# A change to a kernel

A Trainium2 kernel in raw Bass for eight cores. Each change is traced through the code before it is run; then its result is given, and at the end why.

## The inputs

The reference program's inputs, by name, type and shape, before any split over the cores:

~~~text
L0_attn_u: float32 [8, 1024, 512]
L0_attn_in_w: float32 [512, 1536]
L0_attn_in_b: float32 [1536]
L0_attn_short_w: float32 [1536, 3]
L0_attn_short_b: float32 [1536]
L0_attn_mlp_w1: float32 [3, 64]
L0_attn_mlp_b1: float32 [64]
L0_attn_mlp_w2: float32 [64, 64]
L0_attn_mlp_b2: float32 [64]
L0_attn_mlp_w3: float32 [64, 64]
L0_attn_mlp_b3: float32 [64]
L0_attn_mlp_wo: float32 [64, 512]
L0_attn_freq: float32 [1, 64]
L0_attn_filt_bias: float32 [512]
L0_attn_out_w: float32 [512, 512]
L0_attn_out_b: float32 [512]
L0_ffn_router_w: float32 [16, 512]
L0_ffn_router_b: float32 [16]
L0_ffn_w1: float32 [2048, 512]
L0_ffn_b1: float32 [2048]
L0_ffn_w2: float32 [512, 2048]
L0_ffn_b2: float32 [512]
~~~

## The kernel

This version passes the check below. Parts that the changes do not touch are left out, as marked.

~~~python
from contextlib import ExitStack
import numpy as np
import concourse.bass as bass
from concourse import mybir
F32 = mybir.dt.float32
F16 = mybir.dt.float16
ALU = mybir.AluOpType
ACT = mybir.ActivationFunctionType
AX_X = mybir.AxisListType.X
P = 128
NCORES, L, D = 8, 1024, 512
NI, FILT = 3 * D, 64
KD = D // P
NG = D // P
NJ = NI // P
NT = L // P
HF = 512
NCH, NTT = L // HF, HF // P
HID, NE, TOPK = 2048, 16, 4
EPS = 1e-5
NHALF, W = 2, D // 2
GH = NG // NHALF
NPOS = 8
NPAIR = NPOS // 2
FREQ = (0, 2, 4, 6, 1, 3, 5, 7)
# ... lines 26 to 32 stand in the diff
    with ctx:
        def sb(name, offset, shape, dt):
            return nc.alloc_sbuf_tensor_at(name, shape, dt, offset=offset)
        def sem(name):
            return ctx.enter_context(nc.semaphore(name))
        def wait(eng, s, n):
            if n > 0:
                eng.wait_ge(s, n)
        K = 1024
        XS = 384
        XT = XS + 16 * K
        INW = XT + 16 * K
        R56 = INW + 24 * K
        FM = R56 + 24 * K + 64
        IM = FM + 12800
        KH = IM + 12800
        X0 = KH + 34 * K
        KS = X0 + 16 * K
# ... lines 51 to 66 left out
        x0 = sb("x0", X0, [P, NG, L], F32)
# ... lines 68 to 81 left out
        t_m = sb("t_m", IM, [P, 10, W], F32)
        prod_even, prod_odd, prod_1 = ([sb(f"{n}_{k}", at + 4 * K * k, [P, 2, 2, W], F32) for k in range(2)]
                                       for n, at in (("prod_even", VX), ("prod_odd", VX + 8 * K), ("prod_1", X0 + 8 * K)))
        y32 = [sb(f"y32_{i}", KS + 4 * K * i, [P, 2, 2, W], F32) for i in range(2)]
        y_at = (R56, ZHL)
        yh = [sb(f"yh{h}", y_at[h], [P, NPOS, 2, W], F16) for h in range(NHALF)]
        yl = [sb(f"yl{h}", y_at[h] + 8 * K, [P, NPOS, 2, W], F16) for h in range(NHALF)]
        iv = [sb(f"iv{h}", (Z32, KS)[h], [P, NPOS, 2, GH, P], F32) for h in range(NHALF)]
        e_t = sb("e_t", XS, [P, 12, W], F32)
# ... lines 91 to 102 stand in the diff
        ht_lo = [sb(f"ht_lo{m}", X0 + 8 * K * m + 4 * K, [P, KD, HF], F16) for m in range(NCH)]
        NHB = 4
        hid_hi = [sb(f"hid_hi{i}", KS + 2 * K * i, [P, HF], F16) for i in range(NHB)]
        hid_lo = [sb(f"hid_lo{i}", KS + 2 * K * i + K, [P, HF], F16) for i in range(NHB)]
        xn2 = [sb(f"xn2_{i}", KS + 8 * K + 2 * K * i, [P, D], F32) for i in range(2)]
        relu = [sb(f"relu{i}", (KS + 12 * K, XS + 12 * K)[i], [P, HF], F32) for i in range(2)]
        rw_f = sb("rw_f", KS + 14 * K, [P, KD, NE], F32)
# ... lines 110 to 123 stand in the diff
        up_last = [sb(f"up_last{i}", XT + 4 * K * i, [P, L], F32) for i in range(2)]
        assert small <= 224 * K, small
        consts = tables["consts"]
        cuts = np.cumsum((0, P, NJ, 3 * NJ, NJ, 4))
        ident, in_b, short_w, short_b, mlp_v = (consts[:, i:j] for i, j in zip(cuts[:-1], cuts[1:]))
# ... lines 129 to 141 stand in the diff
        inw_in = [sem(f"inw_in{k}") for k in range(KD)]
        eps_d, pad0, tabs = sem("eps_d"), sem("pad0"), sem("tabs")
        st_d, ag_d, sd_d, rs_d, nm_d, xn_d, go = (sem(n) for n in ("st_d", "ag_d", "sd_d", "rs_d", "nm_d", "xn_d", "go"))
        xt_t, xt_h, xt_l = sem("xt_t"), sem("xt_h"), sem("xt_l")
        sw_set = sem("sw_set")
        inw_s, inw_h, inw_l = sem("inw_s"), sem("inw_h"), sem("inw_l")
        f_mm, f_dve, f_sin, k_mm, k_tap, k_fb = (sem(n) for n in ("f_mm", "f_dve", "f_sin", "k_mm", "k_tap", "k_fb"))
        up_mm, up_ev, cv_1, cv_2, vx_p, vx_t, xs_ev = (sem(n) for n in ("up_mm", "up_ev", "cv_1", "cv_2", "vx_p", "vx_t",
                                                                      "xs_ev"))
        bf_d, bf_p = sem("bf_d"), sem("bf_p")
# ... lines 152 to 171 stand in the diff
            return up[s] if s in (2, 3) else up[s % 2]
        def prod(i):
            return prod_1 if i == 1 else (prod_even, prod_odd)[i % 2]
        def up_bank(s):
            return 0 if s == NJ - 1 else 2 + 2 * (s % 2)
# ... lines 177 to 212 stand in the diff
        def tile_at(what, e):
            t, rest = divmod(e - PLAN[what], 2)
            return t if 0 <= t < NTT and not rest else None
        block = ctx.enter_context(nc.Block())
        @block.sync
        def _(sp):
            for t in range(NT):
                sp.dma_start(x_sb[:, t, :], a["x"][t * P:(t + 1) * P, :]).then_inc(x_in[t], 16)
            for k in range(KD):
                sp.dma_start(inw_f[:, k, :], a["in_w"][k * P:(k + 1) * P, :]).then_inc(inw_in[k], 16)
            sp.dma_start(decay[:, :, :], a["decay"].rearrange("(j p) c -> p j c", p=P)).then_inc(decay_in, 16)
            sp.dma_start(fwd_hi[:, :, :], a["fwd_hi"]).then_inc(fwd_in, 16)
# ... lines 225 to 257 stand in the diff
                sp.wait_ge(o_d, (m * NE + NE - 1) * NTT + t + 1)
                sp.dma_start(out[n * P:(n + 1) * P, :], xres[:, n, :]).then_inc(o_st, 16)
            sp.wait_ge(o_st, 16 * NT)
        @block.tensor
        def _(pe):
            mm = nc.tensor.matmul
            def mm3(o, s, m, start, stop):
                mm(o, s[0], m[0], start=start, stop=False)
                mm(o, s[0], m[1], start=False, stop=False)
                return mm(o, s[1], m[0], start=False, stop=stop)
            def filter_layer(n):
                if n:
                    pe.wait_ge(f_sin, n)
                for c in range(2):
                    cs = slice(FILT * c, FILT * (c + 1))
                    if n == 0:
                        last = mm(bank(6)[cs, :], fw1[:, :], zt[:, c * HF:(c + 1) * HF], start=True, stop=True)
                    else:
                        last = mm(bank(6)[cs, :], (fw2, fw3)[n - 1][cs, :], f_h[cs, :], start=True, stop=True)
                last.then_inc(f_mm, 1)
            def transpose_x(t):
# ... lines 279 to 284 left out
                for k in range(KD):
                    last = nc.tensor.transpose(bank(X_BANK[t])[:, k * P:(k + 1) * P], xn[t % 4][:, k * P:(k + 1) * P],
                                               ident[:, :])
                last.then_inc(xt_t, 1)
            def project_part(s, k, halves=range(2)):
                j, b = ORDER[s], up_bank(s)
                js = slice(j * P, (j + 1) * P)
                for c in halves:
                    cs = slice(c * HF, (c + 1) * HF)
                    last = mm3(bank(b + c), (inw_hi[:, k, js], inw_lo[:, k, js]), (xt_hi[:, k, cs], xt_lo[:, k, cs]),
# ... lines 295 to 310 left out
            def transpose_vx(h, r):
# ... lines 312 to 316 left out
                for j in range(4):
                    for g in range(GH):
                        at = pair_bank(r) * HF + j * W + g * P
                        last = nc.tensor.transpose(ps[:, at:at + P],
                                                   vx[:, GH * h + g, (4 * r + j) * P:(4 * r + j + 1) * P], ident[:, :])
                last.then_inc(vx_t, 1)
            def forward(n):
# ... lines 324 to 326 left out
                if n < 2 * NPAIR + 2:
                    wait(pe, k_ev, n - 1)
                else:
                    pe.wait_ge(pt_d, n - 2 * NPAIR - 1)
# ... lines 331 to 340 left out
                for i in range(2):
                    pos = 2 * p + i
                    for ri in range(2):
                        o = bank(pair_bank(n) + i)[:, ri * W:(ri + 1) * W]
                        for src in range(2):
                            at = ((0, 1), (2, 3))[ri][src] if pos == 0 else 1 + 3 * pos + ((0, 1), (1, 2))[ri][src]
                            last = mm3(o, (fwd_hi[:, at, :], fwd_lo[:, at, :]),
                                       (z_hi[:, pos, src, :], z_lo[:, pos, src, :]), src == 0, src == 1)
                last.then_inc(fw_mm, 1)
            def inverse(i):
                h, c, gi = i // 4, i // 2 % 2, i % 2
                pe.wait_ge(y_l, NPAIR * h + 2 * c + 2)
                pe.wait_ge(y_h, NPAIR * h + 2 * c + 2)
                wait(pe, iv_ev, i - 1)
                if i == 0:
                    pe.wait_ge(up_ev, NJ - 1)
                b = 2 + 2 * (i % 2)
                cs = slice(gi * P, (gi + 1) * P)
                for k in range(4):
# ... lines 360 to 366 stand in the diff
                last.then_inc(iv_mm, 1)
            pe.wait_ge(filt_in, 16 * 3)
            filter_layer(0)
# ... lines 370 to 414 left out
            for n in range(3 * NPAIR + 2, 4 * NPAIR):
                forward(n)
            pe.wait_ge(inv_in, 32)
            inverse(0)
            for i in range(1, 5):
                inverse(i)
# ... lines 421 to 435 stand in the diff
                n = m * NTT + t
                pe.wait_ge(xn_2, n + 1)
                if b == B_XT:
                    wait(pe, ht_h, n)
                    wait(pe, ht_l, n)
                    pe.wait_ge(x1_d, NT)
                else:
                    pe.wait_ge(x1_d, t + 1)
                for k in range(KD):
                    last = nc.tensor.transpose(bank(b)[:, k * P:(k + 1) * P], xn2[t % 2][:, k * P:(k + 1) * P],
                                               ident[:, :])
                last.then_inc(ht_t, 1)
            def route(m):
                pe.wait_ge(ht_h, (m + 1) * NTT)
                pe.wait_ge(ht_l, (m + 1) * NTT)
                for t in range(NTT):
                    ts = slice(t * P, (t + 1) * P)
                    for k in range(KD):
                        last = mm3(bank(B_RO[m])[:, t * NE:(t + 1) * NE], (ht_hi[m][:, k, ts], ht_lo[m][:, k, ts]),
                                   (rw_hi[:, k, :], rw_lo[:, k, :]), k == 0, k == KD - 1)
                last.then_inc(ro_mm, 1)
            def mlp_in(n, first=0, end=NTT):
                m, e = divmod(n, NE)
# ... lines 459 to 465 stand in the diff
                    pe.wait_ge(ht_h, m * NTT + end)
                    pe.wait_ge(ht_l, m * NTT + end)
                for k in range(KD):
                    last = mm3(bank(B_HID[n % 3])[:, ts], (w1_hi[:, k, es], w1_lo[:, k, es]),
                               (ht_hi[m][:, k, ts], ht_lo[m][:, k, ts]), k == 0, k == KD - 1)
                if end == NTT:
                    last.then_inc(f1, 1)
            def mlp_out(n):
                e = n % NE
# ... lines 475 to 481 stand in the diff
                i = n % NHB
                for t in range(NTT):
                    ts = slice(t * P, (t + 1) * P)
                    wait(pe, o_d, (n - 1) * NTT + t + 1 if n else 0)
                    mm3(bank(B_ACC + t), (hid_hi[i][:, ts], hid_lo[i][:, ts]), (w2_hi[:, e, :], w2_lo[:, e, :]),
                        True, True).then_inc(f2, 1)
            pe.wait_ge(iv_ev, 2 * NG)
            pe.wait_ge(up_ev, NJ)
# ... lines 490 to 514 stand in the diff
            out_chunk(1, range(NG - 1, NG))
            mlp_in(0, 0, 2)
            for t in range(2, NTT):
# ... lines 518 to 536 left out
        def _(act):
            fn = nc.scalar.activation
# ... lines 539 to 542 left out
            def norm_x(t):
                act.wait_ge(nm_d, t // 4 + 1)
                wait(act, xt_t, t - 3)
                fn(xn[t % 4][:, :], x_sb[:, t, :], ACT.Identity, bias=tables["shift"][:, t:t + 1],
                   scale=tables["rstd"][:, t:t + 1]).then_inc(xn_d, 1)
# ... lines 548 to 557 left out
            def evacuate(s):
                j = ORDER[s]
                src = bank(up_bank(s), 2)
                act.wait_ge(up_mm, s + 1)
                if s < NJ - 1:
                    if s >= 4:
                        act.wait_ge(cv_2, s - 3 if s < 6 else s - 1)
                    fn(up_of(s)[:, :], src, ACT.Identity, bias=in_b[:, j:j + 1], scale=1.0 / SW)
                else:
                    act.wait_ge(up_mm, NJ)
                    for k in range(2):
                        fn(up_last[k][:, :], src, ACT.Identity, bias=tap_bias[k][:, j:j + 1],
                           scale=tap_scale[k][:, j:j + 1])
                g = j % NG
                if j < NG:
                    act.wait_ge(k_tap, NT)
                    if g == NG // 2:
                        act.wait_ge(py_d, 2)
                    acc = x0[:, g, :]
                else:
                    wait(act, vx_p, g - 1)
                    acc = (acc_x1, acc_v)[j // NG - 1][g % 2][:, :]
                fn(acc, src, ACT.Identity, bias=t1_bias[:, j:j + 1], scale=t1_scale[:, j:j + 1]).then_inc(up_ev, 1)
# ... lines 581 to 586 left out
            def split_z(tr, odd):
                act.wait_ge(bf_d, ND * tr + (ND - 3 if odd else ND))
                wait(act, fw_mm, NPAIR * (tr - 1) + 2 + 2 * odd if tr else 0)
                ps_ = slice(4 * odd, 4 * odd + 4)
                fn(z_hi[:, ps_, :, :], z32[:, ps_, :, :], ACT.Copy).then_inc((z_he, z_ho)[odd], 1)
            def take_k(n):
                h, p = divmod(n, NPAIR)
                act.wait_ge(fw_mm, n + 1)
                if n == NPAIR - 1:
                    act.wait_ge(cv_2, 4)
# ... lines 597 to 599 left out
            def split_y(i):
                h, p = divmod(i, NPAIR)
                act.wait_ge(py_d, i + 1)
                if i == 0:
                    act.wait_ge(vx_p, NG)
                if h:
                    act.wait_ge(fw_mm, 3 * NPAIR + p + 1)
                fn(yh[h][:, 2 * p:2 * p + 2, :, :], y32[i % 2][:, :, :, :], ACT.Copy).then_inc(y_h, 1)
            def take_iv(i):
                h, c, gi = i // 4, i // 2 % 2, i % 2
                act.wait_ge(iv_mm, i + 1)
                if h == 0:
                    act.wait_ge(z_le, 4)
                    act.wait_ge(z_lo_, 4)
                else:
# ... lines 615 to 627 stand in the diff
                act.wait_ge(w_in[at], 16 * turn)
                fn(staged(i), staged(i), ACT.Copy, scale=SW).then_inc(w_s, 1)
                act.wait_ge(w_s, i + 1)
                fn(piece_parts(i)[0], staged(i), ACT.Copy).then_inc(w_h, 1)
# ... lines 632 to 635 left out
            act.dma_start(b1[:, :], a["b1"]).then_inc(b1_in, 16)
# ... lines 637 to 657 left out
            act.wait_ge(inw_l, KD)
# ... lines 659 to 690 left out
            evacuate(10)
            split_y(4)
            take_iv(0)
            split_y(5)
            take_iv(1)
            split_y(6)
            take_iv(2)
# ... lines 698 to 715 stand in the diff
                    .then_inc(ht_h, 1)
            def hidden(n):
                act.wait_ge(f1, n + 1)
                wait(act, h_l, n - 1)
                fn(relu[n % 2][:, :], bank(B_HID[n % 3]), ACT.Relu, bias=b1[:, n % NE:n % NE + 1]).then_inc(h_r, 1)
                act.wait_ge(h_r, n + 1)
                wait(act, f2, (n - NHB + 1) * NTT)
                fn(hid_hi[n % NHB][:, :], relu[n % 2][:, :], ACT.Copy).then_inc(h_h, 1)
            act.wait_ge(sm_in, 16 * 3)
            fn(rw_hi[:, :, :], rw_f[:, :, :], ACT.Copy, scale=SW).then_inc(rw_h, 1)
# ... lines 726 to 750 left out
        def _(dve):
            v = nc.vector
            tt, stt = v.tensor_tensor, v.scalar_tensor_tensor
# ... lines 754 to 818 left out
            def butterfly(tr, between=None):
                at = ND * tr
# ... lines 821 to 825 left out
                ends = t_m[:, 6:10, :].rearrange("p (r s) w -> p s r w", r=2)
                at_2, at_6 = FREQ.index(2), FREQ.index(6)
                f73 = slice(FREQ.index(7), FREQ.index(1), -2)
                def done(inst):
                    inst.then_inc(bf_d, 1)
# ... lines 831 to 853 left out
                A, B = t_ab[:, 0:4, :], t_ab[:, 4:8, :]
# ... lines 855 to 869 left out
            def multiply(i):
# ... lines 871 to 882 left out
                for k in range(2):
                    spec = spec_k[:, 2 * p:2 * p + 2, k:k + 1, hs].to_broadcast([P, 2, 2, W])
                    last = tt(prod(i)[k][:, :, :, :], x, spec, ALU.mult)
                    last.then_inc(pt_1, 1)
                dve.wait_ge(pt_1, 2 * i + 2)
                if p == 0:
                    last = tt(prod(i)[0][0:1, 0, 1, :], x[0:1, 0, 1, :], nyq_k[0:1, hs], ALU.mult)
# ... lines 890 to 910 left out
            for j in range(NT):
# ... lines 912 to 928 left out
                if j == 5:
                    dve.wait_ge(tabs, 4)
                    taps_w = short_w.rearrange("p (j k) -> p k j", k=3)
                    for k, shift in enumerate((1, 0)):
                        v.tensor_scalar(tap_scale[k][:, :], taps_w[:, shift, :], 1.0 / SW, None, ALU.mult).then_inc(tabs, 1)
# ... lines 934 to 944 left out
            v.tensor_scalar(b1[:, :], b1[:, :], SW, None, ALU.mult).then_inc(b1_s, 1)
# ... lines 946 to 967 left out
            split_y(5)
            short_conv(10)
            split_y(6)
            def gate(g):
# ... lines 972 to 1051 stand in the diff
            def norm_h(m, t):
                n = m * NTT + t
                wait(dve, ht_t, n - 1)
                v.tensor_scalar(xn2[t % 2][:, :], xres[:, n, :], mv2[:, 2 * n:2 * n + 1], rs2_t[:, n:n + 1],
                                ALU.subtract, ALU.mult).then_inc(xn_2, 1)
# ... lines 1057 to 1061 left out
            def top4(m):
                def by_tile(x):
                    return x[:, :].rearrange("p (t e) -> p t e", t=NTT)
                at = 6 * m
                dve.wait_ge(ro_mm, m + 1)
                stt(lg[:, :], bank(B_RO[m])[:, 0:NTT * NE], 1.0 / SW, rb[:, :], ALU.mult, ALU.add).then_inc(ro_ev, 1)
                dve.wait_ge(ro_ev, m + 1)
                dve.sem_inc(go, 1)
                for t in range(NTT):
                    last = v.max(top8[:, 8 * t:8 * t + 8], lg[:, t * NE:(t + 1) * NE])
                last.then_inc(tk, 1)
                dve.wait_ge(tk, at + 1)
                fourth = top8[:, :].rearrange("p (t e) -> p t e", t=NTT)[:, :, TOPK - 1:TOPK].to_broadcast([P, NTT, NE])
                tt(by_tile(above), by_tile(lg), fourth, ALU.is_gt)
                tt(by_tile(equal), by_tile(lg), fourth, ALU.is_equal).then_inc(tk, 1)
                dve.wait_ge(tk, at + 2)
                v.tensor_reduce(n_above[:, :], by_tile(above), AX_X, ALU.add)
                v.tensor_tensor_scan(rank[:, :], restart[:, :], equal[:, :], 0.0, ALU.mult, ALU.add).then_inc(tk, 1)
                dve.wait_ge(tk, at + 3)
                tt(by_tile(rank), by_tile(rank), n_above[:, :].unsqueeze(2).to_broadcast([P, NTT, NE]), ALU.add) \
                    .then_inc(tk, 1)
                dve.wait_ge(tk, at + 4)
                stt(rank[:, :], rank[:, :], float(TOPK), equal[:, :], ALU.is_le, ALU.mult).then_inc(tk, 1)
                dve.wait_ge(tk, at + 5)
                tt(above[:, :], rank[:, :], above[:, :], ALU.add).then_inc(tk, 1)
                dve.wait_ge(tk, at + 6)
                v.tensor_scalar(pick[m][:, :], above[:, :], 1.0 / (SW * SW), None, ALU.mult).then_inc(pk_d, 1)
# ... lines 1089 to 1091 left out
            def add_block(n):
# ... lines 1093 to 1095 left out
                for t in range(NTT):
                    x1 = xres[:, m * NTT + t, :]
# ... lines 1098 to 1103 left out
            first, second = slice(0, 2), slice(2, NTT)
# ... lines 1105 to 1154 left out
        def _(pool):
            g_ = nc.gpsimd
            tt, stt = g_.tensor_tensor, g_.scalar_tensor_tensor
# ... lines 1158 to 1162 left out
            def butterfly(tr):
                at = NP_ * tr
                x = (ks, ks, xs, xs)[tr][:, tr % 2, :, :]
                A, B = t_ab[:, 0:4, :], t_ab[:, 4:8, :]
                def done(inst):
                    inst.then_inc(bf_p, 1)
# ... lines 1169 to 1174 left out
                wait(pool, bf_d, ND * tr)
                done(tt(A, x[:, 0:4, :], x[:, 4:8, :], ALU.add))
                done(tt(B, x[:, 0:4, :], x[:, 4:8, :], ALU.subtract))
                pool.wait_ge(bf_p, at + 1)
                wait(pool, z_le, tr)
                done(tt(t_c[:, :, :], A[:, 0:2, :], A[:, 2:4, :], ALU.add))
                done(tt(z32[:, FREQ.index(4), :, :], A[:, 0:2, :], A[:, 2:4, :], ALU.subtract))
                pool.wait_ge(bf_p, at + 4)
# ... lines 1183 to 1186 left out
            def last_conv():
                acc = x0[:, NG - 1, :]
                pool.wait_ge(up_ev, NJ)
                tt(acc[:, 1:], acc[:, 1:], up_last[0][:, 0:L - 1], ALU.add).then_inc(cv_1, 1)
                pool.wait_ge(cv_1, NJ)
                tt(acc[:, 2:], acc[:, 2:], up_last[1][:, 0:L - 2], ALU.add).then_inc(cv_2, 1)
            def split_z(tr):
                pool.wait_ge(z_ho, tr + 1)
                wait(pool, fw_mm, NPAIR * tr if tr else 0)
                tt(z_lo[:, 4:8, :, :], z32[:, 4:8, :, :], z_hi[:, 4:8, :, :], ALU.subtract).then_inc(z_lo_, 1)
            def combine(i):
                kr, ki = prod(i)
                pool.wait_ge(pt_d, i + 1)
                if i == 0:
                    pool.wait_ge(bf_d, 3 * ND)
                wait(pool, y_l, i - 1)
# ... lines 1203 to 1237 stand in the diff
                tt(inw_f[:, k, :], inw_f[:, k, :], sw[:, :].to_broadcast([P, NI]), ALU.mult).then_inc(inw_s, 1)
            def split_inw(k):
                pool.wait_ge(inw_h, k + 1)
                tt(inw_lo[:, k, :], inw_f[:, k, :], inw_hi[:, k, :], ALU.subtract).then_inc(inw_l, 1)
            for k in range(KD - 1):
# ... lines 1243 to 1257 left out
            butterfly(3)
            combine(0)
            combine(1)
# ... lines 1261 to 1282 stand in the diff
            split_w(EARLY_W)
            for n in range(NTT):
                add_b2(n)
            for i in range(EARLY_W + 1, READY_W):
                split_w(i)
            for e in range(NE):
                if READY_W + e < NW:
                    split_w(READY_W + e)
# ... lines 1291 to 1294 left out
def layouts(x):
    def cols(v, n):
        return v.reshape(n, P).T
    mlp_v = np.stack([x["L0_attn_mlp_b1"], x["L0_attn_mlp_b2"], x["L0_attn_mlp_b3"],
                      x["L0_attn_freq"].reshape(FILT)], axis=1)
    fw = np.concatenate([x["L0_attn_mlp_w2"], x["L0_attn_mlp_w3"], x["L0_attn_mlp_wo"]], axis=1)
    return {
        "zt_w1": np.concatenate([position_features(), x["L0_attn_mlp_w1"]], axis=1),
        "in_w": x["L0_attn_in_w"],
        "filt_b": x["L0_attn_filt_bias"].reshape(1, D),
        "consts": np.concatenate([np.eye(P, dtype=np.float32), cols(x["L0_attn_in_b"], NJ),
                                  x["L0_attn_short_w"].reshape(NJ, P, 3).transpose(1, 0, 2).reshape(P, 3 * NJ),
# ... lines 1307 to 1313 stand in the diff
        "b1": cols(x["L0_ffn_b1"], NE),
        "w2t": x["L0_ffn_w2"].T,
        "b2": x["L0_ffn_b2"],
# ... lines 1317 to 1320 left out
def transform_matrices():
    q = np.arange(P)
    fwd, inv = [], []
    p = np.arange(P // 2)
    a0 = 2 * np.pi * np.outer(q, 16 * p) / 2048
    a8 = 2 * np.pi * np.outer(q, 8 + 16 * p) / 2048
    none = np.zeros((P, P // 2))
    s0 = -np.sin(a0)
    s0[:, 0] = np.cos(np.pi * q)
    fwd += [np.hstack([np.cos(a0), none]), np.hstack([none, np.cos(a8)]), np.hstack([s0, none]),
            np.hstack([none, -np.sin(a8)])]
# ... lines 1332 to 1344 stand in the diff
    t = np.linspace(0.0, 1.0, L, dtype=f)
    w = (f(2.0 * np.pi) * np.linspace(0.0, L - 1.0, L, dtype=f) / f(L)).astype(f)
    angle = f(0.0001) * w
    return np.stack([t, np.cos(angle), -np.sin(angle)]).astype(f)
def constants():
    f = np.float32
    t = np.linspace(0.0, 1.0, L, dtype=f)
    deltas = np.linspace(np.log(0.01) / 1.5, np.log(0.01) / 0.3, D, dtype=f)
    decay = np.exp(-t[:, None] * np.abs(deltas)[None, :])
    fwd, inv = (parts(m) for m in transform_matrices())
# ... lines 1355 to 1372 left out
~~~

## The check

Each version is built for the chip and then run in the instruction-level simulator with its race detector on. The run must end, and the outputs must be finite and agree with the reference within bounds. A version can fail by a data race, a semaphore race, a deadlock, NaN or inf, wrong values, a read of memory that it has not written, or a refusal by the build. The simulator fills memory that was never written with NaN and refuses most reads of bytes that still belong to an earlier tile.

## Change 1, to the kernel above

~~~diff
--- before.py
+++ after.py
@@ -26,7 +26,7 @@
 NMAT = 4 + 3 * (NPOS - 1)
 C1, C2, C3 = (float(np.cos(np.pi * k / 8)) for k in (1, 2, 3))
 TAN = C3 / C1
-SW, SK, SV, SY = 64.0, 64.0, 64.0, 64.0
+SW, SK, SV = 64.0, 64.0, 64.0
 ORDER = (8, 4, 9, 5, 10, 6, 11, 7, 0, 1, 2, 3)
 def build(nc, a, out):
     ctx = ExitStack()
@@ -91,12 +91,11 @@
         o_t = sb("o_t", VX, [P, 16, W], F32)
         yconv = sb("yconv", R56 + 8 * K, [P, NT, GH, P], F32)
         g_at = (FM, XT)
-        g_hi = [sb(f"g_hi{h}", g_at[h], [P, GH, L], F16) for h in range(NHALF)]
-        g_lo = [sb(f"g_lo{h}", g_at[h] + 4 * K, [P, GH, L], F16) for h in range(NHALF)]
+        gated = [sb(f"gated{h}", g_at[h], [P, GH, L], F32) for h in range(NHALF)]
         wst = [sb(f"wst{i}", at, [P, 1024], F32) for i, at in enumerate(
-            (XT + 8 * K, XT + 12 * K, FM + 8 * K, IM + 4 * K, KH + 8 * K, KH + 12 * K))]
+            (XT + 8 * K, XT + 12 * K, FM + 8 * K, IM + 4 * K))]
         w1_hi, w1_lo = (sb(n, INW + 16 * K * i, [P, KD, HID], F16) for i, n in enumerate(("w1_hi", "w1_lo")))
-        ow_hi, ow_lo = (sb(n, R56 + 16 * K + 4 * K * i, [P, KD, D], F16) for i, n in enumerate(("ow_hi", "ow_lo")))
+        ow = sb("ow", R56 + 16 * K, [P, KD, D], F32)
         w2_hi, w2_lo = (sb(n, KH + 16 * K * i, [P, NE, D], F16) for i, n in enumerate(("w2_hi", "w2_lo")))
         xres = sb("xres", ZHL, [P, NT, D], F32)
         ht_hi = [sb(f"ht_hi{m}", X0 + 8 * K * m, [P, KD, HF], F16) for m in range(NCH)]
@@ -110,14 +109,15 @@
         rw_hi, rw_lo = (sb(n, KS + 14 * K + 256 + 128 * i, [P, KD, NE], F16) for i, n in enumerate(("rw_hi", "rw_lo")))
         rb = sb("rb", KS + 14 * K + 512, [P, NTT * NE], F32)
         restart = sb("restart", KS + 14 * K + 768, [P, NTT * NE], F32)
-        out_b, b2 = (sb(n, IM + 2 * K * i, [P, D], F32) for i, n in enumerate(("out_b", "b2")))
+        b2 = sb("b2", IM + 2 * K, [P, D], F32)
+        out_b = sb("out_b", IM, [1, D], F32)
         small = END
         tables = {}
         for name, n in (("consts", P + 5 * NJ + 4), ("t1_scale", NJ), ("t1_bias", NJ), ("tap_scale0", NJ),
                         ("tap_bias0", NJ), ("tap_scale1", NJ), ("tap_bias1", NJ), ("stats", NT * 6), ("meanvar", NT * 2), ("std", NT), ("rstd", NT), ("shift", NT),
                         ("newton", NT), ("stats2", NT * 6), ("meanvar2", NT * 2), ("std2", NT), ("rstd2", NT),
                         ("newton2", NT), ("eps", 1), ("sw", 1), ("lg", 64), ("top8", 32), ("above", 64),
-                        ("equal", 64), ("n_above", 4), ("rank", 64), ("pick0", 64), ("pick1", 64), ("b1", NE)):
+                        ("equal", 64), ("n_above", 4), ("rank", 64), ("pick0", 64), ("pick1", 64), ("b1", NE), ("ones", P)):
             tables[name] = sb(name, small, [P, n], F32)
             small += -(-4 * n // 32) * 32
         up = [sb(f"up{i}", (R56 + 16 * K, KH + 24 * K)[i // 2] + 4 * K * (i % 2), [P, L], F32) for i in range(4)]
@@ -129,13 +129,13 @@
         (t1_scale, t1_bias, eps, lg, top8, above, equal, n_above, rank,
          b1) = (tables[n] for n in ("t1_scale", "t1_bias", "eps", "lg", "top8", "above", "equal", "n_above", "rank", "b1"))
         sw = tables["sw"]
+        ones = tables["ones"][0:1, :]
         pick = [tables[f"pick{m}"] for m in range(NCH)]
         tap_scale, tap_bias = ([tables[f"tap_{n}{k}"] for k in range(2)] for n in ("scale", "bias"))
         ps = ctx.enter_context(nc.psum_tensor("ps", [P, 8 * HF], F32))
         def bank(i, n=1):
             return ps[:, i * HF:(i + n) * HF]
-        OW_N, NST = 2, 4
-        NW = OW_N + NE
+        NST, NW = 4, NE
         x_in = [sem(f"x_in{t}") for t in range(NT)]
         const_in, filt_in, decay_in, fwd_in, inv_in = (sem(n) for n in ("const_in", "filt_in", "decay_in", "fwd_in",
                                                                       "inv_in"))
@@ -152,20 +152,20 @@
         z_he, z_ho, z_le, z_lo_ = (sem(n) for n in ("z_he", "z_ho", "z_le", "z_lo_"))
         fw_mm, k_ev, kn_d = sem("fw_mm"), sem("k_ev"), sem("kn_d")
         pt_1, pt_d, py_d, y_h, y_l = (sem(n) for n in ("pt_1", "pt_d", "py_d", "y_h", "y_l"))
-        iv_mm, iv_ev, ib_d, ib_p = (sem(n) for n in ("iv_mm", "iv_ev", "ib_d", "ib_p"))
-        g_d, g_h, g_l = sem("g_d"), sem("g_h"), sem("g_l")
-        w_in = [sem(f"w_in{i}") for i in range(NST + OW_N)]
+        iv_mm, iv_ev, ib_d = (sem(n) for n in ("iv_mm", "iv_ev", "ib_d"))
+        g_d = sem("g_d")
+        w_in = [sem(f"w_in{i}") for i in range(NST)]
+        ow_in, one_set = sem("ow_in"), sem("one_set")
         w_h, w_l = sem("w_h"), sem("w_l")
         b1_in, b1_s, sm_in, rw_h, rw_l, w_s = (sem(n) for n in ("b1_in", "b1_s", "sm_in", "rw_h", "rw_l", "w_s"))
         xr_in = [sem(f"xr_in{t}") for t in range(NT)]
-        ob_in, xr_b, xr_b2 = sem("ob_in"), sem("xr_b"), sem("xr_b2")
+        ob_in, b2_in, xr_b2 = sem("ob_in"), sem("b2_in"), sem("xr_b2")
         op_mm, x1_d, st2, ag2, sd2, rs2, xn_2 = (sem(n) for n in ("op_mm", "x1_d", "st2", "ag2", "sd2", "rs2", "xn_2"))
         ht_t, ht_h, ht_l = sem("ht_t"), sem("ht_h"), sem("ht_l")
         ro_mm, ro_ev, tk, pk_d = (sem(n) for n in ("ro_mm", "ro_ev", "tk", "pk_d"))
         f1, f2, h_r, h_h, h_l, o_d, o_st = (sem(n) for n in ("f1", "f2", "h_r", "h_h", "h_l", "o_d", "o_st"))
         ND, NP_ = 13, 8
-        NDI, NPI = 21, 9
-        ODD_SUMS = (0, 2, 4, 6, 8, 12)
+        NDI = 21
         X_BANK = (0, 1, 2, 3, 0, 1, 7, 6)
         TAP_BANK = X_BANK[4:]
         def up_of(s):
@@ -177,36 +177,29 @@
         def pair_bank(n):
             return (0, 6)[n % 2]
         def piece_parts(i):
-            if i < OW_N:
-                return [w[:, 2 * i:2 * i + 2, :] for w in (ow_hi, ow_lo)]
-            e, second = divmod(i - OW_N, 2)
+            e, second = divmod(i, 2)
             if second:
                 return [w[:, 2 * e:2 * e + 2, :] for w in (w2_hi, w2_lo)]
             return [w[:, :, 2 * e * P:(2 * e + 2) * P] for w in (w1_hi, w1_lo)]
         def piece_source(i):
-            if i < OW_N:
-                return a["out_w"][2 * i * P:(2 * i + 2) * P, :].rearrange("(k p) n -> p k n", p=P)
-            e, second = divmod(i - OW_N, 2)
+            e, second = divmod(i, 2)
             if second:
                 return a["w2t"][2 * e * P:(2 * e + 2) * P, :].rearrange("(e p) n -> p e n", p=P)
             return a["w1t"][:, 2 * e * P:(2 * e + 2) * P].rearrange("(k p) n -> p k n", p=P)
         def place(i):
-            return (NST + i, 1) if i < OW_N else ((i - OW_N) % NST, (i - OW_N) // NST + 1)
+            return i % NST, i // NST + 1
         def staged(i):
-            k = KD if i >= OW_N and (i - OW_N) % 2 == 0 else 2
-            return wst[place(i)[0]][:, :].rearrange("p (k n) -> p k n", k=k)
+            return wst[place(i)[0]][:, :].rearrange("p (k n) -> p k n", k=2 if i % 2 else KD)
         def wait_piece_room(eng, i):
             if i == 0:
-                eng.wait_ge(cv_2, NJ - 1)
-            if i == OW_N:
                 eng.wait_ge(up_mm, NJ)
                 eng.wait_ge(iv_mm, 2 * GH)
-            if i == OW_N + 1:
+            if i == 1:
                 eng.wait_ge(pt_d, NHALF * NPAIR)
         PLAN = dict(norm=2, transpose=3)
         ROUTE_AT, TOP_AT = 11, 11
         NB, AHEAD = NCH * NE, 2
-        EARLY_W = OW_N + 3
+        EARLY_W = 3
         READY_W = EARLY_W + 2
         B_RO, B_XT, B_HID, B_ACC = (7, 2), 2, (0, 1, 3), 4
         OP_BANK, FIRST_XT = (0, 1, 6, 7, 4, 5, 2, 3), (0, 1, 6, 7)
@@ -225,33 +218,32 @@
             sp.dma_start(fwd_lo[:, :, :], a["fwd_lo"]).then_inc(fwd_in, 16)
             def load_piece(i):
                 if i == 0:
-                    sp.wait_ge(pt_d, NPAIR + 2)
-                if i == OW_N:
                     sp.wait_ge(up_mm, NJ)
-                if i == OW_N + 2:
+                if i == 2:
                     sp.wait_ge(fw_mm, 4 * NPAIR)
-                if i == OW_N + 3:
+                if i == 3:
                     sp.wait_ge(iv_mm, 2 * NG)
-                if i >= OW_N + NST:
+                if i >= NST:
                     sp.wait_ge(w_l, i - NST + 1)
                 sp.dma_start(staged(i), piece_source(i)).then_inc(w_in[place(i)[0]], 16)
             sp.wait_ge(bf_d, 4 * ND)
             sp.dma_start(inv_hi[:, :, :], a["inv_hi"]).then_inc(inv_in, 16)
             sp.dma_start(inv_lo[:, :, :], a["inv_lo"]).then_inc(inv_in, 16)
-            for i in range(OW_N + 3):
+            sp.wait_ge(cv_2, NJ - 1)
+            sp.dma_start(ow[:, :, :], a["out_w"].rearrange("(k p) n -> p k n", p=P)).then_inc(ow_in, 16)
+            for i in range(3):
                 load_piece(i)
             sp.wait_ge(iv_mm, 2 * NG)
+            sp.dma_start(out_b[:, :], a["out_b"]).then_inc(ob_in, 16)
             for t in range(NT):
                 sp.dma_start(xres[:, t, :], a["x"][t * P:(t + 1) * P, :]).then_inc(xr_in[t], 16)
-            for dst, name in ((out_b, "out_b"), (b2, "b2")):
-                sp.dma_start(dst[:, :], a[name].partition_broadcast(P)).then_inc(ob_in, 16)
-            load_piece(OW_N + 3)
+            sp.dma_start(b2[:, :], a["b2"].partition_broadcast(P)).then_inc(b2_in, 16)
+            load_piece(3)
             sp.wait_ge(ib_d, 2 * NDI)
-            sp.wait_ge(ib_p, 2 * NPI)
             sp.dma_start(rw_f[:, :, :], a["rwt"].rearrange("(k p) n -> p k n", p=P)).then_inc(sm_in, 16)
             sp.dma_start(rb[:, :], a["rb"].partition_broadcast(P)).then_inc(sm_in, 16)
             sp.dma_start(restart[:, :], a["restart"].partition_broadcast(P)).then_inc(sm_in, 16)
-            for i in range(OW_N + NST, NW):
+            for i in range(NST, NW):
                 load_piece(i)
             for n in range(NT):
                 m, t = divmod(n, NTT)
@@ -360,7 +352,7 @@
                     pos = 4 * c + k
                     o = ps[:, b * HF + k * 2 * P:b * HF + (k + 1) * 2 * P]
                     for src in range(2):
-                        at = 2 * src if pos == 0 else 1 + 3 * pos + 1 - src
+                        at = 2 * src if pos == 0 else 1 + 3 * pos + src
                         last = mm3(o, (yh[h][:, pos, src, cs], yl[h][:, pos, src, cs]),
                                    [v[:, at:at + 2, :].rearrange("p a n -> p (a n)") for v in (inv_hi, inv_lo)],
                                    src == 0, src == 1)
@@ -421,15 +413,11 @@
             project(NJ - 1)
             for i in range(5, 8):
                 inverse(i)
-            def out_high(n, g):
+            def out_bias(n):
+                mm(bank(OP_BANK[n]), ones, out_b[:, :], start=True, stop=False)
+            def out_part(n, g):
                 h, gi = divmod(g, GH)
-                high = g_hi[h][:, gi, n * P:(n + 1) * P]
-                mm(bank(OP_BANK[n]), high, ow_hi[:, g, :], start=g == 0, stop=False)
-                mm(bank(OP_BANK[n]), high, ow_lo[:, g, :], start=False, stop=False)
-            def out_low(n, g):
-                h, gi = divmod(g, GH)
-                last = mm(bank(OP_BANK[n]), g_lo[h][:, gi, n * P:(n + 1) * P], ow_hi[:, g, :],
-                          start=False, stop=g == NG - 1)
+                last = mm(bank(OP_BANK[n]), gated[h][:, gi, n * P:(n + 1) * P], ow[:, g, :], start=False, stop=g == NG - 1)
                 if g == NG - 1:
                     last.then_inc(op_mm, 1)
             def transpose_h(m, t, b):
@@ -459,7 +447,7 @@
                 es, ts = slice(e * P, (e + 1) * P), slice(first * P, end * P)
                 wait(pe, h_r, n - 2)
                 if m == 0 and e % 2 == 0:
-                    pe.wait_ge(w_l, OW_N + e + 1)
+                    pe.wait_ge(w_l, e + 1)
                     if e == 2:
                         pe.wait_ge(x1_d, NT)
                 if n in (0, NE):
@@ -475,7 +463,7 @@
                 pe.wait_ge(h_h, n + 1)
                 pe.wait_ge(h_l, n + 1)
                 if n < NE and e % 2 == 0:
-                    pe.wait_ge(w_l, OW_N + e + 2)
+                    pe.wait_ge(w_l, e + 2)
                 if n == 0:
                     pe.wait_ge(x1_d, NT)
                     pe.wait_ge(ro_ev, 1)
@@ -490,25 +478,25 @@
             pe.wait_ge(pt_d, 2 * NPAIR)
             def out_chunk(m, groups):
                 for g in groups:
-                    pe.wait_ge(w_l, g // GH + 1)
-                    pe.wait_ge(g_h, g + 1)
-                    pe.wait_ge(g_l, g + 1)
+                    pe.wait_ge(g_d, g + 1)
                     for n in range(m * NTT, (m + 1) * NTT):
-                        out_high(n, g)
-                        out_low(n, g)
+                        out_part(n, g)
+            pe.wait_ge(ob_in, 16)
+            pe.wait_ge(one_set, 1)
+            pe.wait_ge(ow_in, 16)
+            for n in range(NTT):
+                out_bias(n)
             out_chunk(0, range(GH))
-            pe.wait_ge(ib_d, 2 * NDI - 8)
+            pe.wait_ge(ib_d, NDI + 8)
+            for n in range(NTT, NT):
+                out_bias(n)
             out_chunk(1, range(GH))
-            pe.wait_ge(w_l, OW_N)
-            pe.wait_ge(g_h, NG - 1)
             for n in range(NTT):
-                out_high(n, NG - 2)
-            pe.wait_ge(g_h, NG)
-            pe.wait_ge(g_l, NG)
+                pe.wait_ge(g_d, NG - 1)
+                out_part(n, NG - 2)
             for n in range(NTT):
-                out_low(n, NG - 2)
-                out_high(n, NG - 1)
-                out_low(n, NG - 1)
+                pe.wait_ge(g_d, NG)
+                out_part(n, NG - 1)
             out_chunk(1, range(GH, NG - 1))
             for t in range(2):
                 transpose_h(0, t, FIRST_XT[t])
@@ -615,13 +603,6 @@
                     act.wait_ge(y_l, 2 * NPAIR)
                 fn(iv[h][:, 4 * c:4 * c + 4, :, gi, :], bank(2 + 2 * (i % 2), 2).rearrange("p (f k q) -> p f k q", f=4, k=2),
                    ACT.Copy).then_inc(iv_ev, 1)
-            def split_g(g):
-                h, gi = divmod(g, GH)
-                act.wait_ge(g_d, g + 1)
-                act.wait_ge(fw_mm, 4 * NPAIR)
-                if h:
-                    act.wait_ge(cv_2, NJ)
-                fn(g_hi[h][:, gi, :].rearrange("p (j q) -> p j q", j=NT), yconv[:, :, gi, :], ACT.Copy).then_inc(g_h, 1)
             def split_w(i):
                 wait_piece_room(act, i)
                 at, turn = place(i)
@@ -698,18 +679,11 @@
             take_iv(3)
             split_y(7)
             take_iv(4)
-            for i in range(OW_N):
+            evacuate(11)
+            for i in range(5, 8):
+                take_iv(i)
+            for i in range(EARLY_W):
                 split_w(i)
-            evacuate(11)
-            for i in range(5, 7):
-                take_iv(i)
-            split_g(0)
-            take_iv(7)
-            split_g(1)
-            for i in range(OW_N, EARLY_W):
-                split_w(i)
-            split_g(2)
-            split_g(3)
             def split_h(m, t, b):
                 act.wait_ge(ht_t, m * NTT + t + 1)
                 fn(ht_hi[m][:, :, t * P:(t + 1) * P], bank(b).rearrange("p (k t) -> p k t", k=KD), ACT.Copy) \
@@ -972,80 +946,74 @@
                 h, gi = divmod(g, GH)
                 dve.wait_ge(ib_d, NDI * (h + 1))
                 dve.wait_ge(cv_2, NJ - NG + g + 1)
-                y = yconv[:, :, gi, :]
-                stt(y, y, SY / L, x0[:, g, :].rearrange("p (j q) -> p j q", j=NT), ALU.mult, ALU.mult).then_inc(g_d, 1)
-            def split_g(g):
-                h, gi = divmod(g, GH)
-                dve.wait_ge(g_h, g + 1)
-                g_parts = [v[h][:, gi, :].rearrange("p (j q) -> p j q", j=NT) for v in (g_lo, g_hi)]
-                tt(g_parts[0], yconv[:, :, gi, :], g_parts[1], ALU.subtract) \
-                    .then_inc(g_l, 1)
+                if g == 0:
+                    dve.wait_ge(fw_mm, 4 * NPAIR)
+                stt(gated[h][:, gi, :].rearrange("p (j q) -> p j q", j=NT), yconv[:, :, gi, :], 1.0 / L,
+                    x0[:, g, :].rearrange("p (j q) -> p j q", j=NT), ALU.mult, ALU.mult).then_inc(g_d, 1)
             def inverse_butterfly(h):
-                at, base = NDI * h, NPI * h
-                x = iv[h][:, :, :, :, :].rearrange("p f k g q -> p f k (g q)")
-                def z(f, ri):
-                    return x[:, FREQ.index(f), ri, :]
+                at = NDI * h
+                x = iv[h][:, :, :, :, :].rearrange("p f k g q -> p (f k) (g q)")
                 def y(j):
                     return yconv[:, j, :, :].rearrange("p j g q -> p j (g q)")
-                def e(n):
-                    return e_t[:, n, :]
-                def o(n):
-                    return o_t[:, n, :]
                 def done(inst):
                     inst.then_inc(ib_d, 1)
-                C_, D_, PV, UQ, W1_, W3_, E0 = 0, 1, 2, 4, 6, 7, 8
-                S17, D17, S35, D35, A, B = ODD_SUMS
-                d17s35, d35s17 = slice(D17, S35 + 2, 3), slice(D35, S17, -5)
+                def after(n):
+                    dve.wait_ge(ib_d, at + n)
+                s2, d2, s2v_d2u, d2v_up = (e_t[:, s, :] for s in (slice(0, 2), slice(2, 4), slice(1, 3), slice(5, 2, -2)))
+                base, near, far, mid = e_t[:, 4:6, :], e_t[:, 6:8, :], e_t[:, 8:10, :], e_t[:, 10:12, :]
+                both = e_t[:, 6:10, :]
+                s_odd, d_odd, turns, ab = (o_t[:, s, :] for s in (slice(0, 4), slice(4, 8), slice(8, 12), slice(0, 4)))
+                u17v17, u35v35, d35_s17, d17_s35 = (o_t[:, s, :] for s in (
+                    slice(0, 6, 5), slice(2, 8, 5), slice(6, 0, -5), slice(4, 2, -1)))
+                sums, diffs, across, ends = (o_t[:, s, :] for s in (
+                    slice(12, 14), slice(14, 16), slice(13, 15), slice(12, 16, 3)))
+                f2, f6 = x[:, 2:4, :], x[:, 6:8, :]
+                f13 = x[:, 8:12, :].rearrange("p (f k) w -> p f (k w)", k=2)
+                f75 = x[:, 12:16, :].rearrange("p (f k) w -> p f (k w)", k=2)[:, ::-1, :]
                 dve.wait_ge(iv_ev, 4 * (h + 1))
                 if h == 0:
                     dve.wait_ge(bf_p, 4 * NP_)
-                done(tt(e(C_), z(0, 0), z(0, 1), ALU.add))
-                done(tt(e(D_), z(0, 0), z(0, 1), ALU.subtract))
-                if h == 0:
+                    dve.wait_ge(py_d, 2 * NPAIR)
                     split_y(2 * NPAIR - 1)
-                else:
-                    split_g(GH * h - 1)
-                done(tt(e(slice(PV, PV + 2)), x[:, FREQ.index(2), :, :], x[:, FREQ.index(6), :, :], ALU.add))
-                done(tt(e(slice(UQ, UQ + 2)), x[:, FREQ.index(2), :, :], x[:, FREQ.index(6), :, :], ALU.subtract))
-                dve.wait_ge(ib_d, at + 4)
-                done(tt(e(slice(E0, E0 + 4, 3)), e(slice(C_, C_ + 2)), x[:, FREQ.index(4), :, :], ALU.add))
-                done(tt(e(slice(E0 + 1, E0 + 3)), e(slice(C_, C_ + 2)), x[:, FREQ.index(4), :, :], ALU.subtract))
-                done(tt(e(W1_), e(UQ), e(PV + 1), ALU.subtract))
-                done(tt(e(W3_), e(UQ), e(PV + 1), ALU.add))
-                dve.wait_ge(ib_p, base + 4)
-                done(stt(o(slice(A + 1, B + 1, 3)), o(d35s17), TAN, o(d17s35), ALU.mult, ALU.add))
-                done(stt(o(slice(A + 3, B + 3, 3)), o(d17s35), -TAN, o(d35s17), ALU.mult, ALU.add))
-                dve.wait_ge(ib_d, at + 8)
-                wait(dve, g_l, GH * h)
-                wait(dve, g_h, GH * h)
-                done(tt(y(slice(0, 7, 6)), e(slice(E0, E0 + 2)), e(slice(PV, UQ + 2, 3)), ALU.add))
-                done(tt(y(slice(4, 1, -2)), e(slice(E0, E0 + 2)), e(slice(PV, UQ + 2, 3)), ALU.subtract))
-                done(stt(y(slice(1, 8, 6)), e(slice(W1_, W1_ + 2)), C2, e(slice(E0 + 2, E0 + 4)), ALU.mult, ALU.add))
-                done(stt(y(slice(5, 2, -2)), e(slice(W1_, W1_ + 2)), -C2, e(slice(E0 + 2, E0 + 4)), ALU.mult, ALU.add))
-                dve.wait_ge(ib_d, at + 10)
-                dve.wait_ge(ib_p, base + NPI - 1)
-                done(tt(o(slice(3, 6)), o(slice(A + 1, A + 4)), o(slice(B, B + 3)), ALU.add))
-                dve.wait_ge(ib_d, at + 15)
-                dve.wait_ge(ib_p, base + NPI)
-                one = [slice(n, n + 1) for n in range(16)]
-                done(tt(y(one[0]), y(one[0]), o(one[A]), ALU.add))
-                done(tt(y(one[4]), y(one[4]), o(one[B + 3]), ALU.subtract))
-                for j, n, c in ((slice(1, 6, 4), slice(0, 3, 2), C1), (slice(3, 8, 4), slice(5, 2, -2), -C1),
-                                (one[2], one[1], C2), (one[6], one[4], -C2)):
-                    done(stt(y(j), o(n), c, y(j), ALU.mult, ALU.add))
+                done(tt(s2, f2, f6, ALU.add))
+                done(tt(d2, f2, f6, ALU.subtract))
+                done(tt(s_odd.rearrange("p (f k) w -> p f (k w)", k=2), f13, f75, ALU.add))
+                done(tt(d_odd.rearrange("p (f k) w -> p f (k w)", k=2), f13, f75, ALU.subtract))
+                done(tt(base[:, 0, :], x[:, 0, :], x[:, 4, :], ALU.add))
+                done(tt(base[:, 1, :], x[:, 0, :], x[:, 4, :], ALU.subtract))
+                after(2)
+                done(stt(near, s2v_d2u, C2, x[:, 5:0:-4, :], ALU.mult, ALU.add))
+                done(stt(far, s2v_d2u, -C2, x[:, 5:0:-4, :], ALU.mult, ALU.add))
+                after(6)
+                done(tt(sums, u17v17, u35v35, ALU.add))
+                done(tt(diffs, u17v17, u35v35, ALU.subtract))
+                done(stt(turns[:, 0:2, :], d35_s17, TAN, d17_s35, ALU.mult, ALU.add))
+                done(stt(turns[:, 2:4, :], d17_s35, -TAN, d35_s17, ALU.mult, ALU.add))
+                wait(dve, g_d, GH * h)
+                done(tt(y(slice(0, 1)), base[:, 0:1, :], s2[:, 0:1, :], ALU.add))
+                done(tt(y(slice(4, 5)), base[:, 0:1, :], s2[:, 0:1, :], ALU.subtract))
+                after(12)
+                done(stt(ab, turns, C1, both, ALU.mult, ALU.add))
+                done(stt(mid, across, C2, d2v_up, ALU.mult, ALU.add))
+                after(14)
+                done(tt(y(slice(0, 5, 4)), y(slice(0, 5, 4)), ends, ALU.add))
+                after(15)
+                done(tt(y(slice(1, 6, 4)), ab[:, 1:4:2, :], ab[:, 0:3:2, :], ALU.add))
+                done(tt(y(slice(7, 2, -4)), ab[:, 1:4:2, :], ab[:, 0:3:2, :], ALU.subtract))
+                after(16)
+                done(tt(y(slice(2, 3)), mid[:, 0:1, :], mid[:, 1:2, :], ALU.add))
+                done(tt(y(slice(6, 7)), mid[:, 0:1, :], mid[:, 1:2, :], ALU.subtract))
             for h in range(NHALF):
                 inverse_butterfly(h)
                 for g in range(GH * h, GH * h + GH):
                     gate(g)
-                for g in range(GH * h, GH * h + GH if h else GH - 1):
-                    split_g(g)
             st2_t, mv2, sd2_t, rs2_t, nw2 = (tables[n] for n in ("stats2", "meanvar2", "std2", "rstd2", "newton2"))
             def residual(m, t, b):
                 n = m * NTT + t
                 x1 = xres[:, n, :]
                 dve.wait_ge(op_mm, n + 1)
-                dve.wait_ge(xr_b, n + 1)
-                stt(x1, bank(b), 1.0 / (SY * SW), x1, ALU.mult, ALU.add).then_inc(x1_d, 1)
+                dve.wait_ge(xr_in[n], 16)
+                tt(x1, bank(b), x1, ALU.add).then_inc(x1_d, 1)
             def stats_h(n):
                 dve.wait_ge(x1_d, n + 1)
                 v.bn_stats(st2_t[:, 6 * n:6 * n + 6], xres[:, n, :]).then_inc(st2, 1)
@@ -1203,35 +1171,12 @@
                 y = y32[i % 2]
                 tt(y[:, :, 0, :], kr[:, :, 0, :], ki[:, :, 1, :], ALU.subtract)
                 tt(y[:, :, 1, :], kr[:, :, 1, :], ki[:, :, 0, :], ALU.add).then_inc(py_d, 1)
-            def odd_inverse(h):
-                at = NPI * h
-                x = iv[h][:, :, :, :, :].rearrange("p f k g q -> p f k (g q)")
-                S17, D17, S35, D35, A, B = ODD_SUMS
-                def o(n):
-                    return o_t[:, n, :]
-                def done(inst):
-                    inst.then_inc(ib_p, 1)
-                pool.wait_ge(iv_ev, 4 * (h + 1))
-                if h:
-                    pool.wait_ge(ib_d, NDI * h)
-                f1_, f3_, f5_, f7_ = (x[:, FREQ.index(f), :, :] for f in (1, 3, 5, 7))
-                done(tt(o_t[:, S17:S17 + 2, :], f1_, f7_, ALU.add))
-                done(tt(o_t[:, D17:D17 + 2, :], f1_, f7_, ALU.subtract))
-                done(tt(o_t[:, S35:S35 + 2, :], f3_, f5_, ALU.add))
-                done(tt(o_t[:, D35:D35 + 2, :], f3_, f5_, ALU.subtract))
-                pool.wait_ge(ib_p, at + 4)
-                done(tt(o(A), o(S17), o(S35), ALU.add))
-                done(tt(o(A + 2), o(S17), o(S35), ALU.subtract))
-                done(tt(o(B + 1), o(D17 + 1), o(D35 + 1), ALU.add))
-                done(tt(o(B + 3), o(D17 + 1), o(D35 + 1), ALU.subtract))
-                pool.wait_ge(ib_p, at + NPI - 1)
-                pool.wait_ge(ib_d, NDI * h + 10)
-                done(tt(o(slice(0, 3)), o(slice(A + 1, A + 4)), o(slice(B, B + 3)), ALU.subtract))
             def split_w(i):
                 pool.wait_ge(w_h, i + 1)
                 hi, lo = piece_parts(i)
                 tt(lo, staged(i), hi, ALU.subtract).then_inc(w_l, 1)
             g_.memset(sw[:, :], SW).then_inc(sw_set, 1)
+            g_.memset(ones, 1.0).then_inc(one_set, 1)
             pool.wait_ge(sw_set, 1)
             def scale_inw(k):
                 pool.wait_ge(inw_in[k], 16)
@@ -1261,22 +1206,10 @@
             split_z(3)
             for i in range(2, 2 * NPAIR):
                 combine(i)
-            odd_inverse(0)
-            split_w(0)
             last_conv()
-            odd_inverse(1)
-            for i in range(1, OW_N):
+            for i in range(EARLY_W):
                 split_w(i)
-            def add_out_b(n):
-                pool.wait_ge(xr_in[n], 16)
-                tt(xres[:, n, :], xres[:, n, :], out_b[:, :], ALU.add).then_inc(xr_b, 1)
-            pool.wait_ge(ob_in, 32)
-            for n in range(NTT):
-                add_out_b(n)
-            for i in range(OW_N, EARLY_W):
-                split_w(i)
-            for n in range(NTT, NT):
-                add_out_b(n)
+            pool.wait_ge(b2_in, 16)
             def add_b2(n):
                 pool.wait_ge(xn_2, n + 1)
                 tt(xres[:, n, :], xres[:, n, :], b2[:, :], ALU.add).then_inc(xr_b2, 1)
@@ -1307,7 +1240,7 @@
                                   cols(x["L0_attn_short_b"], NJ), np.concatenate([mlp_v, mlp_v])], axis=1),
         "fw": np.concatenate([fw, fw]),
         "out_w": x["L0_attn_out_w"],
-        "out_b": x["L0_attn_out_b"],
+        "out_b": x["L0_attn_out_b"].reshape(1, D),
         "rwt": x["L0_ffn_router_w"].T,
         "rb": np.concatenate([x["L0_ffn_router_b"]] * NTT),
         "w1t": x["L0_ffn_w1"].T,
@@ -1332,13 +1265,13 @@
     c0, n0 = np.cos(a0).T.copy(), -np.sin(a0).T
     c0[0] *= 0.5
     n0[0] = 0.5 * np.cos(np.pi * q)
-    none = none.T
-    inv += [np.vstack([c0, none]), np.vstack([none, np.cos(a8).T]), np.vstack([n0, none]), np.vstack([none, -np.sin(a8).T])]
+    c8, n8 = np.cos(a8).T, -np.sin(a8).T
+    inv += [np.vstack([c0, c8]), np.vstack([c0, -c8]), np.vstack([n0, n8]), np.vstack([n0, -n8])]
     for f in FREQ[1:]:
         ang = 2 * np.pi * np.outer(q, f + 16 * np.arange(P)) / 2048
         c, s = np.cos(ang), np.sin(ang)
         fwd += [c, -s, -c]
-        inv += [-s.T, c.T, s.T]
+        inv += [c.T, -s.T, -c.T]
     return [np.stack(m, axis=1) for m in (fwd, inv)]
 def position_features():
     f = np.float32
~~~

### Trace

**Step 1. Hunks, in order.**
- `SY` goes.
- `g_hi/g_lo` become `gated` (F32, `[P, GH, L]`, at FM and XT). `wst` shrinks to 4 slots, `ow` is F32 at R56+16K, `out_b` is `[1, D]` at IM, and `ones` is a new table.
- Semaphores: `ib_p`, `g_h`, `g_l`, `xr_b` go; `ow_in`, `one_set`, `b2_in` come. NPI goes and NDI stays 21.
- Piece indices shift by OW_N=2.
- SP loads `ow`, `out_b`, `b2` directly.
- PE: the inverse index becomes `1 + 3 * pos + src`; `out_bias`/`out_part` replace the three-product form.
- ACT: `split_g` goes and the order changes.
- DVE: `gate` writes `gated`; the butterfly is rewritten; `residual` adds directly.
- Pool: `odd_inverse` and `add_out_b` go; a memset of `ones` is added.
- Host: `out_b` is reshaped and the `inv` matrices change.

**Step 2. Count and algebra of the butterfly.** Are there 21 increments per half? s2,d2 (2); s_odd,d_odd (4); base pair (6); near,far (8); sums,diffs (10); turns (12); y0,y4 (14); ab (15); mid (16); y0/y4 update (17); y1/5 and y7/3 (19); y2,y6 (21). This matches NDI.

The new matrices give u = c·re − s·im and v = −s·re − c·im, so y_j = Σ u cos(πfj/8) + v sin(πfj/8). At position 0, x[0] = Y0+Y8 and x[1] = Y0−Y8.
- j=1, even part: x1 + v4 + C2(d2u + s2v) = near1 + near0.
- j=1, odd part: C1·D17u + C3·S17v + C3·D35u + C1·S35v = C1(turns0 + turns1), with `slice(6, 0, -5)` = rows 6,1 and `slice(4, 2, -1)` = rows 4,3.
- j=2: base1 + d2v from rows 5,3, plus C2(D17v + D35v + S17u − S35u) from rows 13,14. This is mid0 + mid1.
- j=4: x0 + u4 − s2u + D17v − D35v; `ends` row 15 supplies the last pair.
- j=5: C1(turns2 + turns3) + far1 + far0, which agrees.

The formulas hold. The waits also hold: ab overwrites rows 0-3 after `after(12)`, when the readers of those rows have completed.

**Step 3. Scales and new operands.** `gate` uses 1/L and `ow` is unscaled, so `tt(x1, bank(b), x1, ALU.add)` needs no factor. It has one PSUM input, which is legal. The bias matmul contracts over one partition: `ones` is `[1,128]`, `out_b` is `[1,512]`, and the output is one full bank. Both matmul operands are fp32. Each bank is opened by `out_bias` with `start=True`, and `out_part` adds with `start=False`. One group uses each bank, so the clearing of `has_written` over a whole bank, which the Trainium skill's PSUM page describes, hurts nobody. `ones` is set by Pool and awaited through `one_set`; `out_b` is awaited through `ob_in`.

**Step 4. `ow` over up0/up1.** Both lie at R56+16K, 8 KiB in all. SP waits `cv_2 >= NJ-1` = 11. Could Pool's twelfth `cv_2` increment stand in for a DVE one? `last_conv` waits `up_ev >= 12`, so it follows `evacuate(11)`. On ACT that is behind `take_iv(4)`, which waits `y_l >= 8`. The eighth is DVE's `split_y(7)`, behind `short_conv(10)` on DVE. So Pool's increment comes after the first 11, and the wait is sound.

**Step 5. Output banks.** Tiles 0-3 use banks 0,1,6,7 and tiles 4-7 use 4,5,2,3. PE has waited `iv_ev` 8, `up_ev` 12 and `pt_d` 8, which cover the printed readers of these banks. The wait `ib_d >= NDI + 8` = 29 is reachable before any `out_chunk(1, ...)` result is needed, so there is no cycle.

**Step 6. Start of butterfly 0.** It waits `iv_ev` 4, `bf_p`, and now `py_d >= 8`. o_t lies over `prod_even`/`prod_odd` at VX, whose last Pool reader is `combine(7)`, the eighth `py_d`. `combine(7)` waits `pt_d` 8 and `y_l` 6, both obtainable before `split_y(7)`. It neither deadlocks nor races on those bytes.

**Step 7. Aliases of `gated`.** `gated0` covers FM to FM+8K, over the forward matrices; `gate(0)` waits `fw_mm >= 16`, which covers them. `gated1` covers XT to XT+8K: gi=0 (g=2) takes XT to XT+4K, gi=1 (g=3) takes XT+4K to XT+8K. The xt tiles are finished with once `up_mm` is 12, implied by `iv_ev` 8, since inverse 5-7 follow `project(11)`.

Another tenant is there: `up_last[i]` at `XT + 4 * K * i`, 4 KiB each. Thus `gated[1][:, 0, :]` is exactly `up_last[0]`. ACT writes it in `evacuate(11)`, ahead of `take_iv(5..7)`, so `iv_ev` 8 orders that write. Its reader is Pool: `tt(acc[:, 1:], acc[:, 1:], up_last[0][:, 0:L - 1], ALU.add).then_inc(cv_1, 1)` in `last_conv`.

What holds `gate(2)` back until that read is done? Its waits are `ib_d >= 26+16` = 42, all DVE's own, and `cv_2 >= 12 - 4 + 2 + 1` = 11. Step 4 showed those 11 are DVE's short convolutions; Pool's increment is the twelfth. So `cv_2` says nothing about `last_conv`.

The rest of DVE's path from butterfly 0 to `gate(2)` has these printed waits: `bf_p`, `py_d` 8 (before `last_conv` on Pool), `iv_ev` 4 and 8, `fw_mm` 16, `g_d` 2 and its own `ib_d`. The `iv_ev` chain goes through ACT, PE, `y_h` and `y_l`; none of the printed waits on it needs `last_conv`. ACT releases `take_iv(5)` straight after `evacuate(11)`, whether or not Pool has begun.

**Step 8. Waits that went with removed blocks.** In the old code the write into XT was ACT's `split_g`, under `if h:` `act.wait_ge(cv_2, NJ)`, which is `cv_2` 12. The old DVE also waited `ib_p >= base + 4` in half 1, and Pool issued `odd_inverse(1)` behind `last_conv`. Both links are gone. `gate(3)` waits `cv_2 >= 12`, so its write over `up_last[1]` is covered; `gate(2)` alone is exposed. Engine queues run independently and meet only through semaphores, as the architecture page of the Trainium skill states. This is an unordered write after read between DVE and Pool.

**Step 9. Remaining places.** `rw_f` over iv1 still waits `ib_d` 42, and the Pool readers of iv are gone. `xres` loads wait `iv_mm` 8, and `residual` waits `xr_in[n]`. `b2` is awaited by `b2_in`. Slots `wst[2]` and `wst[3]` wait `fw_mm` 16 and `iv_mm` 8. ACT's early `split_w` no longer follows `g_d`; whether w1 or w2 meets Z32 or VX depends on offsets in lines left out, so that stays open.

**Step 10. Weighing.** Arithmetic, counts and space look right, and no cycle appears. The missing order in step 7 exists on every schedule. Even if Pool normally reads long before the butterfly ends, no semaphore proves it, and a race detector should report DVE's `gate(2)` write against Pool's read of `up_last[0]`. The forecast is a data race on XT to XT+4K.

Verdict before the run: it fails with a data race (chance of passing: 6 in 100).

### Result

The version failed with a data race.

~~~text
RaceCondition: Single-core race (core 0)
WRITE(gated1_99) without proper synchronization with prior op READ(up_last0_167) which is Pool instruction #70, but this WRITE is only synchronized with Pool instructions through #69.
Prior Instruction I-4253 :  PL TensorTensor out=[dt.float32@x0_60_set+3073:[[4096, 128], [1, 1023]]] in=[dt.float32@x0_60_set+3073:[[4096, 128], [1, 1023]], dt.float32@up_last0_167_set:[[1024, 128], [1, 1023]]] op=AluOpType.add  update:S[cv_1]++1
Current Instruction I-3521 : DVE TensorScalarPtr out=[dt.float32@gated1_99_set:[[2048, 128], [1, 1024]]] in=[dt.float32@yconv_97_set:[[2048, 128], [256, 8], [1, 128]], 0.0009765625, dt.float32@x0_60_set+2048:[[4096, 128], [1, 1024]]] op0=AluOpType.mult reverse0=False op1=AluOpType.mult reverse1=False apply_transpose=False is_tensor_scalar_addr=False is_scalar_tensor_tensor=True is_tensor_tensor_scan=False negate_second_output=False  update:S[g_d]++1
~~~

## Trying a fix

Step 7 found this fault. The message's WRITE is `gate(2)` on `gated1`; its READ is Pool instruction #70, `last_conv`'s add from `up_last0` that increments `cv_1`. DVE is ordered only through #69. The bound of 11 on `cv_2` must become `NJ` before half 1 writes.

~~~diff
--- before.py
+++ after.py
@@ -946,5 +946,5 @@
                 h, gi = divmod(g, GH)
                 dve.wait_ge(ib_d, NDI * (h + 1))
-                dve.wait_ge(cv_2, NJ - NG + g + 1)
+                dve.wait_ge(cv_2, NJ if h else NJ - NG + g + 1)
                 if g == 0:
                     dve.wait_ge(fw_mm, 4 * NPAIR)
~~~

Pool increments `cv_2` to 12 only after waiting for `cv_1` 12, so its read of `up_last0` is then complete. `gate(3)` already needed 12, and `last_conv` depends on neither gate, so no cycle or unreachable count appears. No space changes. The remaining risk is a hidden race from ACT's earlier `split_w` calls or left-out offsets, or a numerical error; the printed algebra and aliases make that the smaller share. Chance of passing: 84 in 100.

The patched version passed the check.

The pass confirms that the count of 12 closes the race, a cure; the patched version was not run on a chip. The try's "must become `NJ`" is too strong: keeping the bound of 11 on `cv_2` and also waiting `cv_1` for `NJ` would cover the first add, the only reader of `up_last[0]`, whose bytes `gate(2)` writes. `gate(2)` now also waits for Pool's second add, so their overlap is given up. The bound for half 0 and `gate(3)` stays as it was, and the printed lines show no other place to mend.

## Why change 1 failed

The deciding rule is from the code, with the skill's architecture page: engines meet only through semaphores, so a count that DVE can reach by its own work orders nothing on Pool.

In the passing kernel ACT's `split_g` wrote the bytes of `up_last[0]` behind `act.wait_ge(cv_2, NJ)`, and `gate` wrote `yconv` in place. A chip could lose `up_last[0]` before the add reads it; the timing there is not run.

The trace in hindsight. Steps 4, 7 and 8 decided it: the count of 11, the overlap and the two removed links hold.

Step 7 splits the `ib_d` wait wrongly as 26+16; the code gives `NDI * (h + 1)` = 21·2, the same 42. Steps 4 and 7 rested on left-out lines for DVE's `short_conv` and `split_y` bodies; the message bears out that `gate(2)` does not wait for the first add. Step 9 left open whether `w1` or `w2` meets Z32 or VX; the patched version keeps that order unchanged, so the simulator accepts it, which proves nothing about a chip.

To carry over. When a change gives an instruction a new output buffer, list every earlier tenant of those bytes and check that its waits, directly or through a chain, put it after every tenant's last access, especially when the wait that did so went with a removed block.
